# A change to a kernel

A Trainium2 kernel in raw Bass. Each change is traced through the code before it is run; then its result is given, and at the end why.

## The inputs

From the reference program:

~~~python
kernel_name = 'mk_adaln_d1_jaxref_r8_1d2f2d'
~~~

The reference program's inputs, by name, type and shape:

~~~text
L0_attn_tokens: float32 [32, 256, 128]
L0_attn_norm_w: float32 [128]
L0_attn_Wq: float32 [128, 1024]
L0_attn_Wkv: float32 [128, 2048]
L0_attn_Wout: float32 [1024, 128]
L0_attn_Wg: float32 [128, 16]
L0_ffn_Wg: float32 [128, 512]
L0_ffn_bg: float32 [512]
L0_ffn_Wu: float32 [128, 512]
L0_ffn_bu: float32 [512]
L0_ffn_Wd: float32 [512, 128]
L0_ffn_bd: float32 [128]
L0_ffn_Wq: float32 [128, 512]
L0_ffn_keys: float32 [4, 64, 2, 64]
L0_ffn_down_embed: float32 [512, 128]
L0_ffn_up_embed: float32 [512, 128]
L0_c: float32 [32, 128]
L0_wmod: float32 [128, 768]
~~~

## The kernel

This version passes the check below. Parts that the changes do not touch are left out, as marked.

~~~python
import concourse.bass as bass
from concourse import mybir
from contextlib import ExitStack
F32 = mybir.dt.float32
F32R = mybir.dt.float32r
ALU = mybir.AluOpType
ACT = mybir.ActivationFunctionType
AX_X = mybir.AxisListType.X
B, N, D = 32, 256, 128
P = 128
TB = N // P
H, DH = 16, 64
NP = H // 2
DI = H * DH
BLOCKS = TB * (TB + 1) // 2
SW = BLOCKS * P
F = 512
FC = F // P
NE = 512
EC = NE // P
RH, NK, KD, TK = 4, 64, 64, 8
NX = NE // NK
NCAND = 20
SCALE = float(DH) ** -0.5
GV = 2 * DI
VCUT = (0, 4, 10, H)
NV = len(VCUT) - 1
LN_EPS = 1e-5
RMS_EPS = 2.0 ** -23
MASKED = -1e30
LARGEST = 3e38
NW = 4
BANK = 512
NMOD = 7
SHARED = (1, 3, 5, 7)
SA, CA, GA, GD, GB, COL = range(NMOD - 1)
def program(nc, x, norm_w, Wq, Wkv, Wout, Wgate, fWg, fbg, fWu, fbu, fWd, fbd, fWq, keys,
            down, up, cond, wmod, out):
    ctx = ExitStack()
    with ctx:
        def sb(name, shape, dt=F32):
            return ctx.enter_context(nc.sbuf_tensor(name, shape, dt))
        def sem(name):
            return ctx.enter_context(nc.semaphore(name))
        ident = sb("ident", [P, P])
# ... lines 46 to 56 left out
        def parts(name, shape):
            return sb(name + "_high", shape, F32R), sb(name + "_low", shape, F32R)
# ... lines 59 to 63 left out
        fwqT = sb("fwqT", [P, RH * D])
        key_sb = sb("key_sb", [NK, RH, 2 * KD])
        keyT = sb("keyT", [P, RH * NK])
        down_sb = sb("down_sb", [P, EC, D])
# ... lines 68 to 77 left out
        mods_dram = nc.dram_tensor("mods_dram", [B, NMOD * D], F32, kind="Internal").ap()
# ... lines 79 to 94 left out
        xT = parts("xT", [P, N])
# ... lines 96 to 133 left out
        w_g, w_u, w_down, w_sim = (spare2[:, n * F:(n + 1) * F] for n in range(4))
        pS = ctx.enter_context(nc.psum_tensor("pS", [P, 2, 2, BANK], F32))
        pW = [ctx.enter_context(nc.psum_tensor(f"pW{n}", [P, BANK], F32)) for n in range(NW)]
# ... lines 137 to 141 left out
        su_pe, su_act, su_dve = sem("su_pe"), sem("su_act"), sem("su_dve")
        mods_stored = sem("mods_stored")
        per = {}
# ... lines 145 to 148 left out
        def at(name, batch, k):
            return batch * per[name][1] + k
        def S(name):
            return per[name][0]
# ... lines 153 to 165 left out
        xT_high, h2T_high, h2T_mod = ev("xT_high", 1), ev("h2T_high", 1), ev("h2T_mod", 1)
# ... lines 167 to 198 left out
            def live(self, off):
                return not isinstance(self.i, int) or 0 <= self.i + off < B
# ... lines 201 to 206 left out
            def bank(self, name, k=0):
                return pW[bank_of[name, k]]
# ... lines 209 to 217 left out
            def wait_free(self, name, k=0, after=(), off=None):
                need = {}
                prev = self.before(name, k)
                for pn, pk, turn in [(*j, off) for j in after] + ([prev] if prev else []):
                    key = self.key(pn, pk)
                    need[key] = max(need.get(key, (turn, 0)), (turn, place[pn, pk] + 1))
                for key, (turn, n) in need.items():
                    e = work_free[key]
                    self.eng.wait_ge(S(e), at(e, self.i + turn, n))
            def filled(self, ins, name, k=0):
                ins.then_inc(S(work_full[self.key(name, k)]), 1)
            def wait_full(self, name, k=0, b=None):
                e = work_full[self.key(name, k)]
                self.eng.wait_ge(S(e), at(e, self.batch(name, k) if b is None else b, place[name, k] + 1))
            def release(self, ins, name, k=0):
                ins.then_inc(S(work_free[self.key(name, k)]), 1)
            def wait_released(self, name, k=0, b=None):
                e = work_free[self.key(name, k)]
                self.eng.wait_ge(S(e), at(e, self.batch(name, k) if b is None else b, place[name, k] + 1))
        def cols_of(k):
            return slice(k * P, (2 * k + 1) * P)
        def den(p):
            return pS[:, p % 2, :, SW:SW + TB]
        def run(eng, body, first=3, tail=1):
            for i in range(-1, first):
                body(i)
            with eng.Fori(first, B - tail) as i:
                body(i)
            for i in range(B - tail, B + 2):
                body(i)
        block = ctx.enter_context(nc.Block())
        @block.sync
        def _(sp):
            sp.dma_start(x_in[:, :, :], x[0:1].rearrange("o (k p) d -> p (o k) d", p=P)).then_inc(S(x_loaded), 16)
            sp.dma_start(nw[:, :], norm_w.rearrange("(d o) -> d o", o=1), allow_slow_non_contiguous=True).then_inc(load_nw, 16)
            for a in range(2):
                sp.dma_start(fwq_sb[:, :, a, :], fWq[:, a * RH * KD:(a + 1) * RH * KD].rearrange("d (h n) -> d h n", h=RH)).then_inc(load_keys, 16)
            sp.dma_start(key_sb[:, :, :], keys.rearrange("h k p n -> k h (p n)")).then_inc(load_keys, 16)
            sp.dma_start(w_qkv[:, 0:DI], Wq).then_inc(load_q, 16)
            sp.dma_start(w_qkv[:, DI:2 * DI], Wkv[:, 0:DI]).then_inc(load_k, 16)
            sp.dma_start(down_sb[:, :, :], down.rearrange("(c p) d -> p c d", p=P)).then_inc(load_down, 16)
            sp.dma_start(w_qkv[:, GV:GV + H], Wgate).then_inc(load_gv, 16)
            sp.dma_start(w_qkv[:, GV + H:], Wkv[:, DI:2 * DI]).then_inc(load_gv, 16)
            sp.dma_start(w_out[:, :, :], Wout.rearrange("(j p) n -> p j n", p=P)).then_inc(load_w, 16)
            sp.dma_start(w_g[:, :], fWg).then_inc(load_w, 16)
            sp.dma_start(w_u[:, :], fWu).then_inc(load_w, 16)
            sp.dma_start(b_g[:, :], fbg.rearrange("(c p) -> p c", p=P), allow_slow_non_contiguous=True).then_inc(load_w, 16)
            sp.dma_start(b_u[:, :], fbu.rearrange("(c p) -> p c", p=P), allow_slow_non_contiguous=True).then_inc(load_w, 16)
            sp.dma_start(w_d[:, :, :], fWd.rearrange("(c p) n -> p c n", p=P)).then_inc(load_w, 16)
            sp.dma_start(w_up[:, :, :], up.rearrange("(c p) n -> p c n", p=P)).then_inc(load_w, 16)
            def load_modA(b):
                sp.dma_start(modA[:, :, :].rearrange("p m d -> p (m d)"),
                             mods_dram[bass.ds(b, 1), SA * D:(CA + 1) * D].broadcast_to([P, 2 * D])).then_inc(S(modA_loaded), 16)
            def body(i):
                w = Work(sp, i)
                if w.live(2):
                    sp.wait_ge(S(xr_ready), at(xr_ready, i + 1, 1))
                    sp.dma_start(x_in[:, :, :], x[bass.ds(i + 2, 1)].rearrange("o (k p) d -> p (o k) d", p=P)).then_inc(S(x_loaded), 16)
                    if isinstance(i, int) and i == -1:
                        sp.wait_ge(su_dve, SU_LINKS)
                        sp.dma_start(mods_dram, mods[:, :, :].rearrange("b m d -> b (m d)")).then_inc(mods_stored, 16)
                        sp.wait_ge(mods_stored, 16)
                    load_modA(i + 2)
                if w.live(0):
                    if w.live(-1):
                        w.wait_released("op")
                    sp.dma_start(x_res[:, :, :], x[bass.ds(i, 1)].rearrange("o (k p) d -> p (o k) d", p=P)).then_inc(S(res_loaded), 16)
                    if w.live(-1):
                        sp.wait_ge(S(h2T_high), at(h2T_high, i - 1, 1))
                    sp.dma_start(col[:, :], mods_dram[bass.ds(i, 1), COL * D:(COL + 2) * D].rearrange("o (d m) -> d (o m)", m=2)).then_inc(S(col_loaded), 16)
                if w.live(-2):
                    w.wait_released("y")
                    sp.dma_start(out[bass.ds(i - 2, 1)].rearrange("o (k p) d -> p (o k) d", p=P), yo[:, :, :]).then_inc(S(out_stored), 16)
                if w.live(-1):
                    sp.dma_start(modC[:, :, :].rearrange("p m d -> p (m d)"),
                                 mods_dram[bass.ds(i - 1, 1), GB * D:(GB + 1) * D].broadcast_to([P, D])).then_inc(S(modC_loaded), 16)
                if w.live(0):
                    if w.live(-1):
                        sp.wait_ge(S(x2g_ready), at(x2g_ready, i - 1, 1))
                    sp.dma_start(modB[:, :, :].rearrange("p m d -> p (m d)"),
                                 mods_dram[bass.ds(i, 1), GA * D:(GD + 1) * D].broadcast_to([P, 2 * D])).then_inc(S(modB_loaded), 16)
            run(sp, body, tail=2)
            sp.wait_ge(S(out_stored), at(out_stored, B, 0))
        @block.gpsimd
        def _(pool):
# ... lines 303 to 310 left out
            def apart():
                pool.nop(nofuse=True)
            def split_weights():
                pool.wait_ge(load_w, 112)
                pool.wait_ge(su_act, 5)
                split = ((s_g, w_g), (s_u, w_u), (s_down, w_down), (s_sim, w_sim))
                for (high, low), whole in split:
                    ins = nc.gpsimd.tensor_copy(high[:, :], whole[:, :])
                ins.then_inc(const_pool, 1)
                pool.wait_ge(const_pool, 3)
                for (high, low), whole in split:
                    ins = nc.gpsimd.tensor_tensor(low[:, :], whole[:, :], high[:, :], ALU.subtract)
                ins.then_inc(const_pool, 1)
            def body(i):
# ... lines 325 to 339 left out
                def products(k):
                    if w.live(-2):
                        for h in range(RH):
                            ins = nc.gpsimd.tensor_tensor(
                                fsum[:, k, h], ex[:, k, h, 0:NX].unsqueeze(2).broadcast_to([P, NX, NK]),
                                ex[:, k, RH + h, :].unsqueeze(1).broadcast_to([P, NX, NK]), ALU.mult)
                        ins.then_inc(S(f_ready[k]), 1)
                def weigh(k):
# ... lines 348 to 360 left out
                def fold(k):
                    if w.live(-2):
# ... lines 363 to 368 left out
                        nc.gpsimd.tensor_tensor(d_t[:, k, :], d_t[:, k, :], wsum[:, k, :], ALU.mult).then_inc(S(eo_ready[k]), 1)
                def rstd1():
                    if w.live(1):
                        pool.wait_ge(S(rstd1_in), at(rstd1_in, i + 1, 1))
                        apart()
                        nc.gpsimd.tensor_scalar(ve1[:, :], mv1[:, :, 1], LN_EPS, None, ALU.add).then_inc(S(pool_chain1), 1)
                        pool.wait_ge(S(pool_chain1), at(pool_chain1, i + 1, 1))
                        nc.gpsimd.tensor_tensor(rs1[:, :], ve1[:, :], expo[:, :], ALU.pow).then_inc(S(rstd1_out), 1)
                def rms1():
                    if w.live(1):
                        pool.wait_ge(S(rstd1_in), at(rstd1_in, i + 1, 2))
                        apart()
                        nc.gpsimd.tensor_scalar(me1[:, :], ms1[:, :], 1.0 / D, RMS_EPS, ALU.mult, ALU.add).then_inc(S(pool_chain1), 1)
                        pool.wait_ge(S(pool_chain1), at(pool_chain1, i + 1, 2))
                        nc.gpsimd.tensor_tensor(rr1[:, :], me1[:, :], expo[:, :], ALU.pow).then_inc(S(rstd1_out), 1)
                def rstd2():
                    if w.live(-1):
                        pool.wait_ge(S(rstd2_in), at(rstd2_in, f, 1))
                        apart()
                        nc.gpsimd.tensor_scalar(ve2[:, :], mv2[:, :, 1], LN_EPS, None, ALU.add).then_inc(S(pool_chain2), 1)
                        pool.wait_ge(S(pool_chain2), at(pool_chain2, f, 1))
                        nc.gpsimd.tensor_tensor(rs2[:, :], ve2[:, :], expo[:, :], ALU.pow).then_inc(S(rstd2_out), 1)
                def add_bias():
                    if w.live(-2):
                        w.wait_released("op", 0, g)
                        pool.wait_ge(S(modB_loaded), at(modB_loaded, g, 16))
                        if w.live(-3):
                            w.wait_released("y", 0, g - 1)
                        nc.gpsimd.tensor_tensor(x2g[:, :, :], x2[:, :, :], modB[:, 1:2, :].broadcast_to([P, TB, D]),
                                                ALU.add).then_inc(S(x2g_ready), 1)
                candidates()
                products(0)
                products(1)
                weigh(0)
                add_bias()
                add_heads(0)
                fold(0)
                rstd2()
                weigh(1)
                rstd1()
                add_heads(1)
                rms1()
                fold(1)
                if isinstance(i, int) and i == 0:
                    split_weights()
            run(pool, body)
        @block.scalar
        def _(act):
            act.dma_start(c_sb[:, :], cond).then_inc(load_c, 16)
            act.dma_start(wmod_sb[:, :], wmod).then_inc(load_wmod, 16)
            act.dma_start(bd_sb[:, :], fbd.rearrange("(o d) -> o d", o=1).broadcast_to([B, D])).then_inc(load_bd, 16)
            act.wait_ge(load_c, 16)
            nc.scalar.activation(c_th[:, :], c_sb[:, :], ACT.Tanh, scale=0.5).then_inc(su_act, 1)
            def prepare():
                act.wait_ge(su_pe, 6)
                nc.scalar.copy(w_sim[:, 0:RH * NK], pS[:, 0, 0, 0:RH * NK])
                nc.scalar.copy(w_sim[:, RH * NK:2 * RH * NK], pS[:, 0, 1, 0:RH * NK]).then_inc(su_act, 1)
                act.wait_ge(load_gv, 32)
                nc.scalar.activation(s_qkv[0][:, GV:], w_qkv[:, GV:], ACT.Copy, scale=nw[:, 0:1]).then_inc(qkv_high, 1)
                act.wait_ge(su_pe, 7)
                nc.scalar.copy(w_down[:, :], pS[:, 1, 0, :]).then_inc(su_act, 1)
            def body(i):
                w = Work(act, i)
                f, g = i - 1, i - 2
                def evacuate(dst, src, name, k=0):
                    w.wait_full(name, k)
                    w.release(nc.scalar.copy(dst, src), name, k)
                def weighted(p):
                    if w.has("PV", p):
                        evacuate(aoT[:, p, :], w.bank("PV", p)[:, 0:N], "PV", p)
                def copy_transposes(p, off):
                    if w.live(off):
                        b = i + off
                        act.wait_ge(S(t_full), at(t_full, b, p + 1))
                        nc.scalar.copy(pT[:, p % 2], pS[:, p % 2, :, 0:SW]).then_inc(S(pT_ready), 1)
                def exp_scores(p):
                    if w.live(0):
                        act.wait_ge(S(max_ready), at(max_ready, i, p + 1))
                        for h in range(2):
                            for k in range(TB):
                                ps = pS[:, p % 2, h, cols_of(k)]
                                ins = nc.scalar.activation(ps, ps, ACT.Exp, bias=nmx[:, p % 2, h, k:k + 1], scale=-1.0, accum_out=den(p)[:, h, k:k + 1])
                        ins.then_inc(S(exp_ready), 1)
                def scale_head(p):
                    if w.live(0):
                        act.wait_ge(S(coef_ready), at(coef_ready, i, p + 1))
                        for k in range(TB):
                            ins = nc.scalar.activation(p_sb[:, p % 2, 1, cols_of(k)], pS[:, p % 2, 1, cols_of(k)], ACT.Copy, scale=coef[:, p % 2, 1, k:k + 1])
                        ins.then_inc(S(p1_ready), 1)
                def queries(p):
                    if w.has("QK", p):
                        evacuate(qk[:, p % 4, :], w.bank("QK", p)[:, :], "QK", p)
                def values(n):
                    if w.has("V", n):
                        k, c = divmod(n, NV)
                        heads = slice(VCUT[c] * DH, VCUT[c + 1] * DH)
                        w.wait_full("V", n)
                        bank = w.bank("V", n)
                        first = 0
                        if c == 0:
                            first = H
                            if k == 0 and w.live(-1):
                                act.wait_ge(S(coef_ready), at(coef_ready, i - 1, NP))
                            nc.scalar.activation(g_th[:, k, :], bank[:, 0:H], ACT.Tanh, scale=0.5)
                        w.release(nc.scalar.copy(v[:, k, heads], bank[:, first:first + heads.stop - heads.start]), "V", n)
                def down_tanh(k):
                    if w.has("D", k):
# ... lines 476 to 495 left out
                def total(k):
                    if w.live(-2):
                        act.wait_ge(S(wsum_ready[k]), at(wsum_ready[k], g, 1))
                        nc.scalar.activation(junk[:, :], wsum[:, k, :], ACT.Copy, accum_out=tot[:, k:k + 1]).then_inc(S(tot_ready[k]), 1)
                def rms_scale():
                    if w.live(1):
                        act.wait_ge(S(rstd1_out), at(rstd1_out, i + 1, 2))
                        for k in range(TB):
                            ins = nc.scalar.activation(xr[:, k, :], h1[:, k, :], ACT.Copy, scale=rr1[:, k:k + 1])
                        ins.then_inc(S(xr_ready), 1)
                def experts(k):
                    if w.has("ET", k):
                        evacuate(eT[:, k].rearrange("p c t -> p (c t)"), w.bank("ET", k)[:, :], "ET", k)
                def modulate_h():
                    if w.has("hT"):
                        w.wait_full("hT")
                        act.wait_ge(S(col_loaded), at(col_loaded, f, 16))
                        o = w.bank("hT")[:, 0:N]
                        nc.scalar.activation(o, o, ACT.Identity, bias=col[:, 0:1], scale=col[:, 1:2]).then_inc(S(h2T_mod), 1)
                def high_part(high, parts, name):
                    if w.has(name):
                        if name == "hT":
                            act.wait_ge(S(h2T_mod), at(h2T_mod, f, 1))
                        else:
                            w.wait_full(name)
                        nc.scalar.copy(parts[0][:, :], w.bank(name)[:, 0:N]).then_inc(S(high), 1)
                copy_transposes(7, -1)
                queries(2)
                values(0)
                queries(3)
                exp_scores(0)
                weighted(6)
                values(3)
                gate_up(1)
                exp_scores(1)
                weighted(7)
                down_tanh(0)
                scale_head(1)
                copy_transposes(0, 0)
                down_tanh(1)
                copy_transposes(1, 0)
                gate_up(2)
                values(1)
                exp_scores(2)
                total(0)
                weighted(0)
                exp_scores(3)
                copy_transposes(2, 0)
                weighted(1)
                queries(4)
                scale_head(3)
                gate_up(3)
                queries(5)
                copy_transposes(3, 0)
                values(4)
                modulate_h()
                high_part(h2T_high, h2T, "hT")
                exp_scores(4)
                queries(6)
                weighted(2)
                values(2)
                exp_scores(5)
                queries(7)
                values(5)
                scale_head(5)
                weighted(3)
                copy_transposes(4, 0)
                copy_transposes(5, 0)
                total(1)
                weighted(4)
                expert_exp(0)
                rms_scale()
                experts(0)
                expert_exp(1)
                high_part(xT_high, xT, "xT")
                weighted(5)
                experts(1)
                exp_scores(6)
                exp_scores(7)
                gate_up(0)
                queries(0)
                copy_transposes(6, 0)
                scale_head(7)
                queries(1)
                if isinstance(i, int) and i == -1:
                    prepare()
            act.wait_ge(su_pe, 3)
            nc.scalar.copy(fwqT[:, :], pS[:, 0, 0, :]).then_inc(su_act, 1)
            act.wait_ge(su_pe, 4)
            nc.scalar.copy(keyT[:, :], pS[:, 0, 1, 0:RH * NK]).then_inc(su_act, 1)
            act.wait_ge(nwq_ready, 1)
            act.wait_ge(load_q, 16)
            nc.scalar.activation(s_qkv[0][:, 0:DI], w_qkv[:, 0:DI], ACT.Copy, scale=nwq[:, 0:1]).then_inc(qkv_high, 1)
            act.wait_ge(load_k, 16)
            nc.scalar.activation(s_qkv[0][:, DI:2 * DI], w_qkv[:, DI:2 * DI], ACT.Copy, scale=nw[:, 0:1]).then_inc(qkv_high, 1)
            run(act, body)
        @block.vector
        def _(dve):
            n_links = {ln1_chain: 0, attn_chain: 0, head_chain: 0, tail_chain: 0}
            def link(ins, chain, b):
                n_links[chain] += 1
# ... lines 597 to 604 left out
            def su_link(ins):
                su[0] += 1
                ins.then_inc(su_dve, 1)
                dve.wait_ge(su_dve, su[0])
            def stats1(b):
                dve.wait_ge(S(x_loaded), at(x_loaded, b, 16))
# ... lines 611 to 617 left out
            def modulate1(b):
                dve.wait_ge(S(rstd1_out), at(rstd1_out, b, 1))
                if not isinstance(b, int) or b > 0:
                    dve.wait_ge(S(modA_loaded), at(modA_loaded, b - 1, 16))
                for k in range(TB):
# ... lines 623 to 631 left out
            dve.wait_ge(load_c, 16)
            dve.wait_ge(su_act, 1)
            su_link(nc.vector.scalar_tensor_tensor(out=c_silu[:, :], in0=c_th[:, :], scalar=1.0, in1=c_sb[:, :], op0=ALU.add, op1=ALU.mult))
            su_link(nc.vector.tensor_scalar(c_silu[:, :], c_silu[:, :], 0.5, None, ALU.mult))
            dve.wait_ge(su_pe, 1)
            nc.vector.tensor_copy(cT[:, :], pW[0][:, 0:B])
            su_link(nc.vector.tensor_copy(cT0[:, :], pW[0][:, 0:1].broadcast_to([P, P])))
            dve.wait_ge(load_nw, 16)
# ... lines 640 to 656 left out
            def split_rest():
                split_qkv([(2 * P, DI, nwq), (DI + 2 * P, 2 * DI, nw)])
                dve.wait_ge(qkv_high, 3)
                split_qkv([(GV, 3 * DI + H, nw)])
            def modulations():
# ... lines 662 to 674 left out
                su_link(nc.vector.tensor_tensor(mods[:, GD, :], mods[:, GB, :], bd_sb[:, :], ALU.mult))
            def scale_weights():
                dve.wait_ge(load_w, 112)
                nc.vector.tensor_scalar(w_out[:, :, :], w_out[:, :, :], 0.5, None, ALU.mult)
                nc.vector.tensor_scalar(w_d[:, :, :], w_d[:, :, :], 0.5, None, ALU.mult)
                nc.vector.tensor_scalar(w_up[:, :, :], w_up[:, :, :], 0.5, None, ALU.mult)
                nc.vector.tensor_scalar(b_gh[:, :], b_g[:, :], 0.5, None, ALU.mult).then_inc(const_dve, 1)
            def body(i):
                w = Work(dve, i)
                f, g = i - 1, i - 2
                first = isinstance(i, int) and i == -1
                def row_max(s):
                    if w.live(0):
                        dve.wait_ge(S(s_full), at(s_full, i, s + 1))
                        apart()
                        for h in range(2):
                            for k in range(TB):
                                ps = pS[:, s % 2, h, cols_of(k)]
                                ins = nc.vector.tensor_tensor_reduce(out=ps, in0=ps, in1=mask[:, (1 - k) * P:2 * P], scale=-1.0, scalar=LARGEST,
                                                                     op0=ALU.add, op1=ALU.min, accum_out=nmx[:, s % 2, h, k:k + 1])
                        ins.then_inc(S(max_ready), 1)
                def normalise(p):
                    if w.live(0):
                        if p == 0:
                            w.wait_released("V", 0)
                            w.wait_released("V", NV)
                        dve.wait_ge(S(exp_ready), at(exp_ready, i, p + 1))
                        link(nc.vector.reciprocal(den(p), den(p)), attn_chain, i)
                        ins = nc.vector.scalar_tensor_tensor(out=coef[:, p % 2], in0=g_th[:, :, 2 * p:2 * p + 2].rearrange("p k h -> p h k"),
                                                             scalar=1.0, in1=den(p), op0=ALU.add, op1=ALU.mult)
                        ins.then_inc(S(coef_ready), 1)
                        dve.wait_ge(S(coef_ready), at(coef_ready, i, p + 1))
                        if p == NP - 1:
                            done(attn_chain)
                        mine = slice(0, 1) if p in SHARED else slice(0, 2)
                        for k in range(TB):
                            o = p_sb[:, p % 2, mine, cols_of(k)]
                            ins = nc.vector.tensor_tensor(o, pS[:, p % 2, mine, cols_of(k)],
                                                          coef[:, p % 2, mine, k:k + 1].broadcast_to(o.shape), ALU.mult)
                        ins.then_inc(S(p_ready), 1)
                        if p == 1 and isinstance(i, int) and i == 0:
                            modulations()
# ... lines 717 to 719 left out
                        ins = nc.vector.scalar_tensor_tensor(out=d_t[:, k, :], in0=d_t[:, k, :], scalar=1.0, in1=w.bank("D", k)[:, :],
                                                             op0=ALU.add, op1=ALU.mult)
# ... lines 722 to 727 left out
                def gate_product(c):
                    if w.has("GU", c):
                        dve.wait_ge(S(gu_prod), at(gu_prod, w.batch("GU", c), c + 1))
                        w.release(nc.vector.scalar_tensor_tensor(out=g_t[:, c, :], in0=g_t[:, c, :], scalar=1.0, in1=w.bank("GU", c)[:, 0:N],
                                                                 op0=ALU.add, op1=ALU.mult), "GU", c)
                def low_part(high, parts, name):
                    if w.has(name):
                        dve.wait_ge(S(high), at(high, w.batch(name), 1))
                        w.release(nc.vector.tensor_tensor(parts[1][:, :], w.bank(name)[:, 0:N], parts[0][:, :], ALU.subtract), name)
                def ln1_stats():
                    if w.live(1) and not first:
                        stats1(i + 1)
                def ln1_modulate():
                    if w.live(1) and not first:
                        modulate1(i + 1)
# ... lines 743 to 767 left out
                def shift(k):
                    if w.has("sim", k):
                        w.wait_full("sim", k)
                        sim = w.bank("sim", k)[:, :].rearrange("p (a h n) -> p a h n", a=2, n=NK)
                        heads = slice(k * RH, (k + 1) * RH)
                        apart()
# ... lines 774 to 777 left out
                        w.release(nc.vector.tensor_tensor(sh[:, k].rearrange("p (a h) n -> p a h n", a=2), sim,
                                                          top_s[:, :, heads, 0:1].broadcast_to([P, 2, RH, NK]), ALU.subtract), "sim", k)
                        if k == TB - 1:
                            nc.vector.tensor_tensor(top_d[:, :, :, :], top_s[:, :, :, :], top_s[:, :, :, 0:1].broadcast_to([P, 2, TB * RH, TK]),
# ... lines 782 to 794 left out
                def choose(k, half):
                    if w.live(-2):
                        if k == 0 and half == 0:
                            dve.wait_ge(S(rz_ready), at(rz_ready, g, 1))
                        dve.wait_ge(S(f_ready[k]), at(f_ready[k], g, 1))
                        for h in range(half * RH // 2, (half + 1) * RH // 2):
                            ins = nc.vector.tensor_scalar(fexp[:, k, h, :], fsum[:, k, h].rearrange("p i j -> p (i j)"),
                                                          top8[:, k, h, TK - 1:TK], rz[:, k, h:h + 1], ALU.is_ge, ALU.mult)
                        if half == 1:
                            ins.then_inc(S(masks_ready), 1)
                def finish():
                    if w.has("y"):
                        w.wait_full("y")
                        dve.wait_ge(S(modC_loaded), at(modC_loaded, g, 16))
                        o = w.bank("y")[:, 0:N].rearrange("p (k d) -> p k d", k=TB)
                        nc.vector.tensor_tensor(o, o, modC[:, 0:1, :].broadcast_to([P, TB, D]), ALU.mult).then_inc(S(y_gated), 1)
                        dve.wait_ge(S(y_gated), at(y_gated, g, 1))
                        dve.wait_ge(S(x2g_ready), at(x2g_ready, g, 1))
                        if w.live(-3):
                            dve.wait_ge(S(out_stored), at(out_stored, g, 0))
                        w.release(nc.vector.tensor_tensor(yo[:, :, :], o, x2g[:, :, :], ALU.add), "y")
                thresholds()
                row_max(0)
                choose(0, 0)
                choose(0, 1)
                row_max(1)
                normalise(0)
                bias_product(1)
                gate_product(1)
                normalise(1)
                gated_down(0)
                choose(1, 0)
                gated_down(1)
                row_max(2)
                row_max(3)
                bias_product(2)
                normalise(2)
                ln2_stats()
                gate_product(2)
                choose(1, 1)
                normalise(3)
                ln1_stats()
                ln2_modulate()
                bias_product(3)
                gate_product(3)
                row_max(4)
                row_max(5)
                low_part(h2T_high, h2T, "hT")
                normalise(4)
                shift(0)
                normalise(5)
                ln1_modulate()
                shift(1)
                row_max(6)
                row_max(7)
                low_part(xT_high, xT, "xT")
                normalise(6)
                finish()
                bias_product(0)
                normalise(7)
                gate_product(0)
                if first:
                    split_rest()
                if isinstance(i, int) and i == 0:
                    scale_weights()
            run(dve, body)
        @block.tensor
        def _(pe):
            mm, tp = nc.tensor.matmul, nc.tensor.transpose
            pe.wait_ge(const_pool, 2)
            pe.wait_ge(su_dve, 2)
            tp(pW[0][:, 0:B], c_silu[:, :], ident[0:B, 0:B]).then_inc(su_pe, 1)
            pe.wait_ge(su_dve, 3)
            pe.wait_ge(load_wmod, 16)
            mm(pW[3][:, 0:2 * D], cT0[:, :], wmod_sb[:, 0:2 * D], start=True, stop=True).then_inc(su_pe, 1)
            pe.wait_ge(load_keys, 48)
            for h in range(RH):
                ins = tp(pS[:, 0, 0, h * D:(h + 1) * D], fwq_sb[:, h].rearrange("d p n -> d (p n)"), ident[:, :])
            ins.then_inc(su_pe, 1)
            for h in range(RH):
                ins = tp(pS[:, 0, 1, h * NK:(h + 1) * NK], key_sb[:, h, :], ident[0:NK, 0:NK])
            ins.then_inc(su_pe, 1)
            mm(pS[0:B, 1, 0, :], cT[:, :], wmod_sb[:, 0:BANK], start=True, stop=True)
            mm(pS[0:B, 1, 1, 0:6 * D - BANK], cT[:, :], wmod_sb[:, BANK:6 * D], start=True, stop=True).then_inc(su_pe, 1)
            pe.wait_ge(su_act, 3)
            for a in range(2):
                rows = slice(a * KD, (a + 1) * KD)
                for h in range(RH):
                    ins = mm(pS[:, 0, a, h * NK:(h + 1) * NK], fwqT[rows, h * D:(h + 1) * D], keyT[rows, h * NK:(h + 1) * NK],
                             start=True, stop=True)
            ins.then_inc(su_pe, 1)
            pe.wait_ge(su_dve, 4)
            def transpose_down():
                pe.wait_ge(load_down, 16)
                pe.wait_ge(su_dve, 5)
                for c in range(EC):
                    ins = tp(pS[:, 1, 0, c * P:(c + 1) * P], down_sb[:, c, :], ident[:, :])
                ins.then_inc(su_pe, 1)
            def mm3(o, lhs, rhs):
                mm(o, lhs[0], rhs[0], start=True, stop=False)
                mm(o, lhs[0], rhs[1], start=False, stop=False)
                return mm(o, lhs[1], rhs[0], start=False, stop=True)
            def cols(parts, lo, hi):
                return parts[0][:, lo:hi], parts[1][:, lo:hi]
            def body(i):
                w = Work(pe, i)
                f, g = i - 1, i - 2
                if isinstance(i, int) and i == 0:
                    pe.wait_ge(su_act, 5)
                def transpose_rows(name, rows):
                    w.wait_free(name)
                    for k in range(TB):
                        ins = tp(w.bank(name)[:, k * P:(k + 1) * P], rows[:, k, :], ident[:, :])
                    w.filled(ins, name)
                def project_qk(p):
                    if w.has("QK", p):
                        if p == 0:
                            w.wait_released("xT")
                        if isinstance(i, int) and i <= 0:
                            pe.wait_ge(qkv_low, 1 if i < 0 else 2)
                        w.wait_free("QK", p)
                        bank = w.bank("QK", p)
                        mm3(bank[:, 0:N], cols(s_qkv, p * P, (p + 1) * P), cols(xT, 0, N))
                        w.filled(mm3(bank[:, N:2 * N], cols(s_qkv, DI + p * P, DI + (p + 1) * P), cols(xT, 0, N)), "QK", p)
                def project_v(n):
                    if w.has("V", n):
                        k, c = divmod(n, NV)
                        lo = GV + (H + VCUT[c] * DH if c else 0)
                        hi = GV + H + VCUT[c + 1] * DH
                        if isinstance(i, int) and i == 0:
                            pe.wait_ge(qkv_low, 3)
                        w.wait_free("V", n)
                        w.filled(mm3(w.bank("V", n)[:, 0:hi - lo], cols(xT, k * P, (k + 1) * P), cols(s_qkv, lo, hi)), "V", n)
                def scores(p):
                    if w.live(0):
                        w.wait_released("QK", p, i)
                        if p >= 2 or not (isinstance(i, int) and i == 0):
                            pe.wait_ge(S(pT_ready), at(pT_ready, i, p - 1))
                        ps = pS[:, p % 2]
                        for h in range(2):
                            r = slice(h * DH, (h + 1) * DH)
                            mm(ps[:, h, 0:P], qk[r, p % 4, 0:P], qk[r, p % 4, N:N + P], start=True, stop=True, skip_group_check=True)
                        for h in range(2):
                            r = slice(h * DH, (h + 1) * DH)
                            ins = mm(ps[:, h, P:SW], qk[r, p % 4, P:N], qk[r, p % 4, N:2 * N], start=False, stop=True, skip_group_check=True)
                        ins.then_inc(S(s_full), 1)
                def transpose_scores(p, off):
                    if w.live(off):
                        pe.wait_ge(S(p_ready), at(p_ready, i + off, p + 1))
                        if p in SHARED:
                            pe.wait_ge(S(p1_ready), at(p1_ready, i + off, SHARED.index(p) + 1))
                        for h in range(2):
                            for b in range(BLOCKS):
                                ins = tp(pS[:, p % 2, h, b * P:(b + 1) * P], p_sb[:, p % 2, h, b * P:(b + 1) * P], ident[:, :])
                        ins.then_inc(S(t_full), 1)
                def weigh_values(p):
                    if w.has("PV", p):
                        if 2 * p in VCUT:
                            for k in range(TB):
                                w.wait_released("V", k * NV + VCUT.index(2 * p))
                        pe.wait_ge(S(pT_ready), at(pT_ready, w.batch("PV", p), p + 1))
                        w.wait_free("PV", p)
                        bank = w.bank("PV", p)
                        for h in range(2):
                            hd = slice((2 * p + h) * DH, (2 * p + h + 1) * DH)
                            mm(bank[h * DH:(h + 1) * DH, 0:N], v[:, 0, hd], pT[:, p % 2, h, 0:2 * P],
                               start=True, stop=False, skip_group_check=True)
                        for h in range(2):
                            hd = slice((2 * p + h) * DH, (2 * p + h + 1) * DH)
                            ins = mm(bank[h * DH:(h + 1) * DH, P:N], v[:, 1, hd], pT[:, p % 2, h, 2 * P:3 * P],
                                     start=False, stop=True, skip_group_check=True)
                        w.filled(ins, "PV", p)
                def transpose_x():
                    if w.has("xT"):
                        pe.wait_ge(S(xr_ready), at(xr_ready, i + 1, 1))
                        transpose_rows("xT", xr)
                def transpose_h():
                    if w.has("hT"):
                        pe.wait_ge(S(h2_ready), at(h2_ready, f, 1))
                        if isinstance(i, int) and i == 1:
                            pe.wait_ge(const_pool, 4)
                        transpose_rows("hT", h2)
                def project_out():
                    if w.has("op"):
                        w.wait_released("PV", NP - 1, f)
                        if isinstance(i, int) and i == 1:
                            pe.wait_ge(const_dve, 1)
                        w.wait_free("op")
                        for k in range(TB):
                            for p in range(NP):
                                ins = mm(w.bank("op")[:, k * D:(k + 1) * D], aoT[:, p, k * P:(k + 1) * P], w_out[:, p, :],
                                         start=p == 0, stop=p == NP - 1)
                        w.filled(ins, "op")
                def similarity(k):
                    if w.has("sim", k):
                        if k == 0:
                            w.wait_released("hT")
                        w.wait_free("sim", k)
                        w.filled(mm3(w.bank("sim", k)[:, :], cols(h2T, k * P, (k + 1) * P), cols(s_sim, 0, 2 * RH * NK)), "sim", k)
                def project_down(k):
                    if w.has("D", k):
# ... lines 996 to 1003 left out
                def transpose_experts(k):
                    if w.has("ET", k):
                        pe.wait_ge(S(eo_ready[k]), at(eo_ready[k], g, 1))
                        w.wait_free("ET", k)
                        for c in range(EC):
                            ins = tp(w.bank("ET", k)[:, c * P:(c + 1) * P], d_t[:, k, c * P:(c + 1) * P], ident[:, :])
                        w.filled(ins, "ET", k)
                def project_ffn(k):
                    if w.has("y"):
                        if k == 0:
                            w.wait_free("y", 0, after=[("GU", c) for c in range(FC)], off=-2)
                        o = w.bank("y")[:, k * D:(k + 1) * D]
                        for c in range(FC):
                            mm(o, g_t[:, c, k * P:(k + 1) * P], w_d[:, c, :], start=c == 0, stop=False)
                        w.wait_released("ET", k)
                        for c in range(EC):
                            ins = mm(o, eT[:, k, c, :], w_up[:, c, :], start=False, stop=c == EC - 1)
                        if k == TB - 1:
                            w.filled(ins, "y")
                project_v(0)
                scores(0)
                transpose_scores(7, -1)
                project_qk(2)
                project_qk(3)
                project_v(3)
                scores(1)
                weigh_values(6)
                gate_up(1)
                weigh_values(7)
                project_down(0)
                project_v(1)
                transpose_scores(0, 0)
                project_down(1)
                gate_up(2)
                transpose_scores(1, 0)
                scores(2)
                scores(3)
                project_out()
                weigh_values(0)
                weigh_values(1)
                transpose_scores(2, 0)
                project_qk(4)
                gate_up(3)
                project_qk(5)
                project_v(4)
                transpose_scores(3, 0)
                scores(4)
                transpose_h()
                scores(5)
                weigh_values(2)
                project_qk(6)
                project_v(2)
                similarity(0)
                project_v(5)
                project_qk(7)
                weigh_values(3)
                transpose_scores(4, 0)
                similarity(1)
                transpose_scores(5, 0)
                transpose_experts(0)
                weigh_values(4)
                weigh_values(5)
                scores(6)
                scores(7)
                transpose_x()
                transpose_experts(1)
                project_ffn(0)
                project_ffn(1)
                gate_up(0)
                project_qk(0)
                transpose_scores(6, 0)
                project_qk(1)
                if isinstance(i, int) and i == -1:
                    transpose_down()
            run(pe, body)
LN1_LINKS, ATTN_LINKS, HEAD_LINKS, TAIL_LINKS, SU_LINKS = 4, NP, 4, 2, 9
_INS = ['L0_attn_tokens', 'L0_attn_norm_w', 'L0_attn_Wq', 'L0_attn_Wkv', 'L0_attn_Wout', 'L0_attn_Wg', 'L0_ffn_Wg',
        'L0_ffn_bg', 'L0_ffn_Wu', 'L0_ffn_bu', 'L0_ffn_Wd', 'L0_ffn_bd', 'L0_ffn_Wq', 'L0_ffn_keys', 'L0_ffn_down_embed',
        'L0_ffn_up_embed', 'L0_c', 'L0_wmod']
def kernel(**inputs):
    import numpy as _np
    import concourse.bacc as _bacc
    from concourse import mybir as _mybir
    from concourse.bass_utils import run_bass_kernel_spmd as _run
    nc = _bacc.Bacc("TRN2", target_bir_lowering=False, num_devices=1)
    arrays, args = {}, []
    for name in _INS:
        a = _np.ascontiguousarray(inputs[name])
        arrays[f"in_{name}"] = a
        args.append(nc.dram_tensor(f"in_{name}", a.shape, _mybir.dt.from_np(a.dtype), kind="ExternalInput").ap())
    out = nc.dram_tensor("out", (B, N, D), _mybir.dt.float32, kind="ExternalOutput").ap()
    program(nc, *args, out)
    r = _run(nc, [arrays], core_ids=[0])
    return r.results[0]["out"]
~~~

## The check

Each version is built for the chip and then run in the instruction-level simulator with its race detector on. The run must end, and the outputs must be finite and agree with the reference within bounds. A version can fail by a data race, a semaphore race, a deadlock, NaN or inf, wrong values, a read of memory that it has not written, or a refusal by the build. The simulator fills memory that was never written with NaN and refuses most reads of bytes that still belong to an earlier tile.

## Change 1, to the kernel above

~~~diff
--- before.py
+++ after.py
@@ -396,6 +396,11 @@
                             w.wait_released("y", 0, g - 1)
                         nc.gpsimd.tensor_tensor(x2g[:, :, :], x2[:, :, :], modB[:, 1:2, :].broadcast_to([P, TB, D]),
                                                 ALU.add).then_inc(S(x2g_ready), 1)
+                if isinstance(i, int) and i == 0:
+                    split_weights()
+                    rstd1()
+                    rms1()
+                    return
                 candidates()
                 products(0)
                 products(1)
@@ -409,8 +414,6 @@
                 add_heads(1)
                 rms1()
                 fold(1)
-                if isinstance(i, int) and i == 0:
-                    split_weights()
             run(pool, body)
         @block.scalar
         def _(act):
@@ -419,14 +422,15 @@
             act.dma_start(bd_sb[:, :], fbd.rearrange("(o d) -> o d", o=1).broadcast_to([B, D])).then_inc(load_bd, 16)
             act.wait_ge(load_c, 16)
             nc.scalar.activation(c_th[:, :], c_sb[:, :], ACT.Tanh, scale=0.5).then_inc(su_act, 1)
-            def prepare():
+            def key_weights():
                 act.wait_ge(su_pe, 6)
-                nc.scalar.copy(w_sim[:, 0:RH * NK], pS[:, 0, 0, 0:RH * NK])
-                nc.scalar.copy(w_sim[:, RH * NK:2 * RH * NK], pS[:, 0, 1, 0:RH * NK]).then_inc(su_act, 1)
+                nc.scalar.copy(w_sim[:, :], pW[0][:, :]).then_inc(su_act, 1)
+            def value_weights():
                 act.wait_ge(load_gv, 32)
                 nc.scalar.activation(s_qkv[0][:, GV:], w_qkv[:, GV:], ACT.Copy, scale=nw[:, 0:1]).then_inc(qkv_high, 1)
+            def down_weights():
                 act.wait_ge(su_pe, 7)
-                nc.scalar.copy(w_down[:, :], pS[:, 1, 0, :]).then_inc(su_act, 1)
+                nc.scalar.copy(w_down[:, :], pW[1][:, :]).then_inc(su_act, 1)
             def body(i):
                 w = Work(act, i)
                 f, g = i - 1, i - 2
@@ -519,6 +523,58 @@
                         else:
                             w.wait_full(name)
                         nc.scalar.copy(parts[0][:, :], w.bank(name)[:, 0:N]).then_inc(S(high), 1)
+                if isinstance(i, int) and i == -1:
+                    rms_scale()
+                    high_part(xT_high, xT, "xT")
+                    value_weights()
+                    queries(0)
+                    queries(1)
+                    return
+                if isinstance(i, int) and i == 0:
+                    key_weights()
+                    down_weights()
+                    exp_scores(0)
+                    values(0)
+                    exp_scores(1)
+                    queries(2)
+                    scale_head(1)
+                    copy_transposes(0, 0)
+                    queries(3)
+                    copy_transposes(1, 0)
+                    values(3)
+                    exp_scores(2)
+                    values(1)
+                    weighted(0)
+                    exp_scores(3)
+                    weighted(1)
+                    queries(4)
+                    scale_head(3)
+                    copy_transposes(2, 0)
+                    values(4)
+                    copy_transposes(3, 0)
+                    queries(5)
+                    exp_scores(4)
+                    weighted(2)
+                    values(2)
+                    exp_scores(5)
+                    weighted(3)
+                    queries(6)
+                    scale_head(5)
+                    copy_transposes(4, 0)
+                    values(5)
+                    queries(7)
+                    copy_transposes(5, 0)
+                    rms_scale()
+                    exp_scores(6)
+                    weighted(4)
+                    high_part(xT_high, xT, "xT")
+                    exp_scores(7)
+                    weighted(5)
+                    queries(0)
+                    scale_head(7)
+                    copy_transposes(6, 0)
+                    queries(1)
+                    return
                 copy_transposes(7, -1)
                 queries(2)
                 values(0)
@@ -577,8 +633,6 @@
                 copy_transposes(6, 0)
                 scale_head(7)
                 queries(1)
-                if isinstance(i, int) and i == -1:
-                    prepare()
             act.wait_ge(su_pe, 3)
             nc.scalar.copy(fwqT[:, :], pS[:, 0, 0, :]).then_inc(su_act, 1)
             act.wait_ge(su_pe, 4)
@@ -813,6 +867,28 @@
                         if w.live(-3):
                             dve.wait_ge(S(out_stored), at(out_stored, g, 0))
                         w.release(nc.vector.tensor_tensor(yo[:, :, :], o, x2g[:, :, :], ALU.add), "y")
+                if isinstance(i, int) and i == 0:
+                    row_max(0)
+                    row_max(1)
+                    normalise(0)
+                    normalise(1)
+                    row_max(2)
+                    row_max(3)
+                    ln1_stats()
+                    normalise(2)
+                    normalise(3)
+                    row_max(4)
+                    row_max(5)
+                    normalise(4)
+                    normalise(5)
+                    ln1_modulate()
+                    row_max(6)
+                    row_max(7)
+                    low_part(xT_high, xT, "xT")
+                    normalise(6)
+                    normalise(7)
+                    scale_weights()
+                    return
                 thresholds()
                 row_max(0)
                 choose(0, 0)
@@ -855,8 +931,6 @@
                 gate_product(0)
                 if first:
                     split_rest()
-                if isinstance(i, int) and i == 0:
-                    scale_weights()
             run(dve, body)
         @block.tensor
         def _(pe):
@@ -880,15 +954,14 @@
             for a in range(2):
                 rows = slice(a * KD, (a + 1) * KD)
                 for h in range(RH):
-                    ins = mm(pS[:, 0, a, h * NK:(h + 1) * NK], fwqT[rows, h * D:(h + 1) * D], keyT[rows, h * NK:(h + 1) * NK],
+                    ins = mm(pW[0][:, (a * RH + h) * NK:(a * RH + h + 1) * NK], fwqT[rows, h * D:(h + 1) * D], keyT[rows, h * NK:(h + 1) * NK],
                              start=True, stop=True)
             ins.then_inc(su_pe, 1)
             pe.wait_ge(su_dve, 4)
             def transpose_down():
                 pe.wait_ge(load_down, 16)
-                pe.wait_ge(su_dve, 5)
                 for c in range(EC):
-                    ins = tp(pS[:, 1, 0, c * P:(c + 1) * P], down_sb[:, c, :], ident[:, :])
+                    ins = tp(pW[1][:, c * P:(c + 1) * P], down_sb[:, c, :], ident[:, :])
                 ins.then_inc(su_pe, 1)
             def mm3(o, lhs, rhs):
                 mm(o, lhs[0], rhs[0], start=True, stop=False)
@@ -899,8 +972,6 @@
             def body(i):
                 w = Work(pe, i)
                 f, g = i - 1, i - 2
-                if isinstance(i, int) and i == 0:
-                    pe.wait_ge(su_act, 5)
                 def transpose_rows(name, rows):
                     w.wait_free(name)
                     for k in range(TB):
@@ -912,6 +983,8 @@
                             w.wait_released("xT")
                         if isinstance(i, int) and i <= 0:
                             pe.wait_ge(qkv_low, 1 if i < 0 else 2)
+                        if isinstance(i, int) and i == 0 and p == 2:
+                            pe.wait_ge(su_act, 5)
                         w.wait_free("QK", p)
                         bank = w.bank("QK", p)
                         mm3(bank[:, 0:N], cols(s_qkv, p * P, (p + 1) * P), cols(xT, 0, N))
@@ -923,11 +996,15 @@
                         hi = GV + H + VCUT[c + 1] * DH
                         if isinstance(i, int) and i == 0:
                             pe.wait_ge(qkv_low, 3)
+                            if n == 0:
+                                pe.wait_ge(su_act, 4)
                         w.wait_free("V", n)
                         w.filled(mm3(w.bank("V", n)[:, 0:hi - lo], cols(xT, k * P, (k + 1) * P), cols(s_qkv, lo, hi)), "V", n)
                 def scores(p):
                     if w.live(0):
                         w.wait_released("QK", p, i)
+                        if p == 1 and isinstance(i, int) and i == 0:
+                            pe.wait_ge(su_dve, 5)
                         if p >= 2 or not (isinstance(i, int) and i == 0):
                             pe.wait_ge(S(pT_ready), at(pT_ready, i, p - 1))
                         ps = pS[:, p % 2]
@@ -1020,6 +1097,45 @@
                             ins = mm(o, eT[:, k, c, :], w_up[:, c, :], start=False, stop=c == EC - 1)
                         if k == TB - 1:
                             w.filled(ins, "y")
+                if isinstance(i, int) and i == 0:
+                    scores(0)
+                    transpose_down()
+                    scores(1)
+                    project_v(0)
+                    project_qk(2)
+                    project_v(3)
+                    project_qk(3)
+                    project_v(1)
+                    transpose_scores(0, 0)
+                    scores(2)
+                    transpose_scores(1, 0)
+                    weigh_values(0)
+                    scores(3)
+                    weigh_values(1)
+                    project_qk(4)
+                    project_v(4)
+                    transpose_scores(2, 0)
+                    scores(4)
+                    transpose_scores(3, 0)
+                    project_qk(5)
+                    weigh_values(2)
+                    scores(5)
+                    project_v(2)
+                    project_qk(6)
+                    weigh_values(3)
+                    project_v(5)
+                    project_qk(7)
+                    transpose_scores(4, 0)
+                    scores(6)
+                    transpose_scores(5, 0)
+                    weigh_values(4)
+                    scores(7)
+                    transpose_x()
+                    weigh_values(5)
+                    project_qk(0)
+                    transpose_scores(6, 0)
+                    project_qk(1)
+                    return
                 project_v(0)
                 scores(0)
                 transpose_scores(7, -1)
@@ -1073,8 +1189,6 @@
                 project_qk(0)
                 transpose_scores(6, 0)
                 project_qk(1)
-                if isinstance(i, int) and i == -1:
-                    transpose_down()
             run(pe, body)
 LN1_LINKS, ATTN_LINKS, HEAD_LINKS, TAIL_LINKS, SU_LINKS = 4, NP, 4, 2, 9
 _INS = ['L0_attn_tokens', 'L0_attn_norm_w', 'L0_attn_Wq', 'L0_attn_Wkv', 'L0_attn_Wout', 'L0_attn_Wg', 'L0_ffn_Wg',
~~~

### Trace

1. The diff, in order.
- Pool, `i == 0`: runs only `split_weights`, `rstd1`, `rms1`, then returns.
- Scalar setup: `prepare` becomes `key_weights` (reads `pW[0]`, `su_act` 4), `value_weights` (`qkv_high` 3) and `down_weights` (reads `pW[1]`, `su_act` 5).
- Scalar, `i == -1`: `rms_scale`, `high_part`, `value_weights`, `queries(0)`, `queries(1)`.
- Scalar, `i == 0`: a new order of `exp_scores`, `values`, `queries`, `scale_head`, `copy_transposes`, `weighted`.
- Vector, `i == 0`: a new list of `row_max`, `normalise`, `ln1_*`, `low_part`, `scale_weights`.
- Tensor setup: key products go to `pW[0]` and down transposes to `pW[1]`. The `su_dve` 5 wait moves to `scores(1)`, the `su_act` 5 wait to `project_qk(2)`, and a `su_act` 4 wait is added in `project_v(0)`.
- Tensor, `i == 0`: a new order that starts `scores(0)`, `transpose_down`, `scores(1)`, `project_v(0)`, `project_qk(2)`, `project_v(3)`, `project_qk(3)`.

2. Pool at `i == 0`. The dropped calls whose guards are printed (`products`, `fold`, `rstd2`, `add_bias`) need `live(-1)` or `live(-2)`, so they are dead for batch -1 or -2. The guards of `candidates`, `weigh` and `add_heads` are left out. `split_weights` waits `load_w` 112 (seven loads of 16) and `su_act` 5, which the scalar engine gives early in its own `i == 0`. It no longer sits behind `rstd1`/`rms1`; those feed batch 1, whose `rms_scale` comes late. No cycle shows here.

3. Setup counts. `su_act` goes 1 (`c_th`), 2 (`fwqT`), 3 (`keyT`), 4 (`w_sim`), 5 (`w_down`), the last two now at the head of scalar `i == 0`. `su_pe` 6 comes from setup. `su_pe` 7 comes from `transpose_down` after `scores(0)`, which needs only the QK 0 release from the `i == -1` body. `down_weights` therefore gets its count.

4. Does `scores(1)` ever get `su_dve` 5? In the passing code `transpose_down` needed it at the end of tensor `i == -1`, before `scores(0)`, so the fifth link does not depend on vector `i == 0`. The link itself is in left-out lines, but the passing order places it early enough.

5. Contents of `w_sim`. Column `(a * RH + h) * NK` runs from 0 to 448, each 64 wide, 512 fp32 in all, exactly one bank. The order matches the old two copies (a = 0 in 0:256, a = 1 in 256:512). The values are as before.

6. Row tiles in `pW[0]`. `rows = slice(a * KD, (a + 1) * KD)` gives partitions 0:64 for a = 0 and 64:128 for a = 1. The old outputs were `pS[:, 0, 0]` and `pS[:, 0, 1]`, two banks; now both go to one. The product (a=0, h=3) is followed by (a=1, h=0) with no wait. The Trainium skill's page "PSUM — Partial Sum Buffer" says that TensorE writes from different row tiles into one bank and quadrant can collide, and that software must synchronise them. This is a real hazard on the chip. Whether the race detector models two writes of one engine to disjoint columns is not shown, so this stays possible rather than certain.

7. Other uses of `pW[0]` and `pW[1]`. The bank map is left out. Setup writes `pW[0]` for `cT` and waits `su_dve` 3 before going on. The new waits before V 0 (`su_act` 4) and QK 2 (`su_act` 5) suggest those jobs own banks 0 and 1; nothing further can be claimed.

8. `pS[:, 0]` before `scores(0)`: its earlier contents went out in the `fwqT` and `keyT` copies, covered by `su_act` 3. `pS[:, 1]` before `scores(1)`: the modulation products are covered by `su_dve` 5, as far as the printed lines tell.

9. First trip of the attention chain at `i == 0`, with `VCUT = (0, 4, 10, H)` and `NV = 3`. V jobs follow `k, c = divmod(n, NV)`, so V 0 is (k=0, c=0) and V 3 is (k=1, c=0). Both carry gate columns and write `g_th[:, k, :]`.
- Tensor: `scores(0)`, `transpose_down`, `scores(1)`, `project_v(0)`, `project_qk(2)`, `project_v(3)` can be issued as their banks come free.
- Vector: `row_max(0)` and `row_max(1)` raise `max_ready` to 2. Then `normalise(0)` starts.
- Scalar: `key_weights`, `down_weights`, `exp_scores(0)` (`exp_ready` 1), `values(0)`, `exp_scores(1)` (`exp_ready` 2), `queries(2)`, then `scale_head(1)`.

10. What does `normalise(0)` need? With p == 0 it runs `w.wait_released("V", 0)` and `w.wait_released("V", NV)`, the second being V 3. The release of V 3 is attached only to the copy in `values(3)` on the scalar engine. The first wait is met by `values(0)`. For the second, the scalar list reads `scale_head(1)`, `copy_transposes(0, 0)`, `queries(3)`, `copy_transposes(1, 0)`, `values(3)`.

11. What does `scale_head(1)` need? `act.wait_ge(S(coef_ready), at(coef_ready, i, p + 1))` with i = 0 and p = 1 asks for 2. `coef_ready` rises by one in each `normalise`. The vector list has `normalise(0)` then `normalise(1)`, and `normalise(0)` has not passed its V 3 wait, so `coef_ready` is 0.

12. Could the V 3 wait pass on another release? The maps `key` and `place` are left out. If V has its own semaphore in the order 0, 3, 1, 4, 2, 5, then V 3 needs 2 and only 1 has come. In numeric order it needs 4. If V shared a semaphore with QK in tensor order (V 0, QK 2, QK 3, V 3), it would need 4 while `values(0)` and `queries(2)` have given 2. The wait also has to protect the read of `g_th[:, 1, :]`, written only in `values(3)`. If it did pass early, it would not do its work.

13. The old scalar order checked against the same wait: `values(0)`, `queries(3)`, `exp_scores(0)`, `values(3)`, `exp_scores(1)`, then `scale_head(1)`. There V 3 is released before the coefficient wait, so no cycle existed. The new order moves `values(3)` behind both `scale_head(1)` and `copy_transposes(0, 0)`. The latter closes a second cycle: it needs `t_full` 1, from `transpose_scores(0, 0)`, which waits `p_ready` 1 from `normalise(0)`.

14. Remaining order at `i == 0`, briefly. V releases run 0, 3, 1, 4, 2, 5 on both engines, QK runs 2 to 7 then 0 and 1, and PV runs 0 to 5, so per-name counts keep their order. Nothing here breaks the cycle, because each engine's sequencer holds at its wait.

15. Weighing. The scalar engine waits at `scale_head(1)` for `normalise(1)`; the vector engine waits in `normalise(0)` for `values(3)`, which stands behind `scale_head(1)`. No timing avoids this. The row-tile sharing of `pW[0]` occurs earlier but is only possibly reported. The forecast is a deadlock in the first batch.

Verdict before the run: it deadlocks (chance of passing: 3 in 100).

### Result

The version failed with a data race.

~~~text
PsumBankConflict: PSUM bank conflict (core 0): PE WRITE(pW0) and the earlier PE WRITE(pW0) both use PSUM bank 4, partitions 0-31, and nothing orders them: the earlier instruction is PE instruction #16 and engine PE is only synchronized with PE instructions through #10. PSUM collision: two Tensor Engine matmuls from different row tiles (stationary operands at SBUF partitions 0 and 64, tiling mode 64x128) write the same PSUM bank quadrant (partitions 0-127 and 0-127) without ordering. The PE array runs different row tiles of one tiling mode concurrently; on trn2 this is NRT error 1004 (PSUM_COLLISION) at 4 or more fp32 columns per matmul and silently wrong sums at 1-2 columns.
Prior Instruction I-2768 :  PE Matmult out=[dt.float32@pW0_set+192:[[512, 128], [1, 64]]] in=[dt.float32@keyT_set+192:[[256, 64], [1, 64]], dt.float32@fwqT_set+384:[[512, 64], [1, 128]]] start_tensor_calc=True stop_tensor_calc=True tile_size=(64, 128) tile_position=(0, 0) 
Current Instruction I-2769 :  PE Matmult out=[dt.float32@pW0_set+256:[[512, 128], [1, 64]]] in=[dt.float32@keyT_set+16384:[[256, 64], [1, 64]], dt.float32@fwqT_set+32768:[[512, 64], [1, 128]]] start_tensor_calc=True stop_tensor_calc=True tile_size=(64, 128) tile_position=(64, 0) 
Prior Instruction Traceback:
  File 
~~~

## Trying a fix

Step 6 found it: I-2768 (a=0, h=3) and I-2769 (a=1, h=0), row tiles 0 and 64, both write `pW[0]`. A completion wait between halves must order them. Steps 10, 11 and 13 give the hidden deadlock: `values(3)` must precede `scale_head(1)`.

~~~diff
--- before.py
+++ after.py
@@ -142,4 +142,5 @@
         su_pe, su_act, su_dve = sem("su_pe"), sem("su_act"), sem("su_dve")
         mods_stored = sem("mods_stored")
+        su_rows = sem("su_rows")
         per = {}
         def ev(name, n):
@@ -538,9 +539,9 @@
                     exp_scores(1)
                     queries(2)
+                    values(3)
+                    queries(3)
                     scale_head(1)
                     copy_transposes(0, 0)
-                    queries(3)
                     copy_transposes(1, 0)
-                    values(3)
                     exp_scores(2)
                     values(1)
@@ -558,6 +559,6 @@
                     values(2)
                     exp_scores(5)
+                    queries(6)
                     weighted(3)
-                    queries(6)
                     scale_head(5)
                     copy_transposes(4, 0)
@@ -957,4 +958,7 @@
                     ins = mm(pW[0][:, (a * RH + h) * NK:(a * RH + h + 1) * NK], fwqT[rows, h * D:(h + 1) * D], keyT[rows, h * NK:(h + 1) * NK],
                              start=True, stop=True)
+                if a == 0:
+                    ins.then_inc(su_rows, 1)
+                    pe.wait_ge(su_rows, 1)
             ins.then_inc(su_pe, 1)
             pe.wait_ge(su_dve, 4)
~~~

The wait on `su_rows` orders the row tiles without moving `su_pe` counts. `values(3)` now feeds `normalise(0)` before `scale_head(1)` waits. `queries(3)` and `queries(6)` move into tensor order, so neither `project_v(1)` nor `weigh_values(3)` can stall on a bank released later. The left-out bank map remains the risk: `pW[0]` and `pW[1]` must be free of xT, QK 0 and QK 1 during setup. A pass is more likely than not. Chance of passing: 70 in 100.

The patched version passed the check.

The pass confirms the patch as a whole on the simulator; it was not run on a chip. The `su_rows` wait cures the row-tile fault and gives up the overlap of the two halves in setup. Moving `values(3)` takes back part of the new scalar order; no run tested that move alone. Moving `queries(3)` and `queries(6)` rests on a guess at the left-out bank map, and the need for it is unproven. The words "during setup" in the try are too narrow: `pW[0]` holds the key products until `key_weights` reads them at `i == 0`, and `transpose_down` writes `pW[1]` only then, after `scores(0)`.

## Why change 1 failed

The deciding rule, in the PSUM page and the message alike, goes by bank and quadrant: two row tiles of one tiling mode must not write one unordered, whichever columns they use. The unchanged kernel used `pS[:, 0, a, ...]`, one bank per row tile. A chip would be harmed: the PSUM page gives error 1004 from 4 fp32 columns per matmul, and these write 64.

The trace in hindsight. Step 6 found the exact pair but closed it as "possible rather than certain", because the detector's treatment of "disjoint columns" was "not shown". The rule it cited goes by bank and quadrant, so columns were no defence. The loop prints no wait between the two products, and the stated check counts races. Step 15 then put the deadlock first although it conceded that the sharing "occurs earlier": the products are in setup, ahead of `run(pe, body)`.

The deadlock of steps 10 to 13 was not seen in a run, since the race ended the only failing one. From the printed lines it is likely. The patched version does not have it, because `values(3)` now precedes `scale_head(1)`. The tensor order that step 12 gives, V 0, QK 2, QK 3, V 3, is that of the unchanged list; the list for `i == 0` puts `project_v(3)` before `project_qk(3)`. Which one `place` follows is left out, but two releases are too few under either.

To carry over. When matmul outputs are packed into fewer PSUM banks, list each stationary operand's start partition: different row tiles of one tiling mode need different banks or quadrants, or a wait for the earlier one's completion, even when their columns are disjoint.
